# State-space mixer in chunks, followed by a quantised gated feed-forward layer

A Trainium2 kernel in raw Bass, and a series of changes to it. Each change is traced through the code, then its result is given.

The kernel normalises its input, computes per-head step sizes and decays, and then runs 16 bodies (8 head groups by 2 sequences) of 8 channel tiles each. Within a body, TensorE does the projections, chunk scores, states and output products in eight PSUM banks, while VectorE, ScalarE and GpSimd evacuate, gate, square and split values into high and low float32r parts. A feed-forward stage with unpacked integer weights follows. SBUF is reused in layers: the `pre` buffers share space with the later `main` buffers, and the feed-forward buffers share space with all of `main`. Order between engines and DMAs comes only from explicit semaphores and their counts, so each overlay is safe only where a wait covers it.

## The inputs

The reference program's inputs, by name, type and shape:

~~~text
L0_attn_hidden_states: float32 [2, 512, 512]
L0_attn_in_proj_w: float32 [18560, 512]
L0_attn_conv_w: float32 [10240, 1, 4]
L0_attn_conv_b: float32 [10240]
L0_attn_dt_bias: float32 [128]
L0_attn_D: float32 [128]
L0_attn_norm_w: float32 [8192]
L0_attn_out_proj_w: float32 [512, 8192]
L0_ffn_w1: int32 [5504, 64]
L0_ffn_s1: float32 [11008]
L0_ffn_w2: int32 [5504, 64]
L0_ffn_s2: float32 [11008]
L0_ffn_w3: int32 [5504, 64]
L0_ffn_s3: float32 [11008]
~~~

## The kernel

This version passes the check below. Parts that the changes do not touch are left out, as marked.

~~~python
from contextlib import ExitStack
import concourse.bass as bass
from concourse import mybir
ALU = mybir.AluOpType
ACT = mybir.ActivationFunctionType
F32 = mybir.dt.float32
R32 = mybir.dt.float32r
I32 = mybir.dt.int32
P = 128
SEQS, SEQ, DIM = 2, 512, 512
KT = DIM // P
HEADS, HD = 128, 64
GROUPS, CHUNK = 8, 128
INTER = HEADS * HD
GCH = INTER // GROUPS
HALF = GCH // 2
GH = HEADS // GROUPS
NC = SEQ // CHUNK
TT = SEQS * SEQ // P
CONVS = GCH // P + 2
TILES = GCH // P
BODIES = SEQS * GROUPS
NQ = 4
Q_DT, Q_DEC, Q_CS, Q_CD = range(NQ)
EPS = 1e-5
DT_MIN, DT_MAX = 0.001, 100.0
HIDDEN = 1376
MT = HIDDEN // P
MREST = HIDDEN - MT * P
SH = 4
Q_BUFS = (2, 1, 1)
LN_TILES = [(0, 2), (2, 4), (4, 8)]
X_POS = [0, 2, 4, 5, 6, 7, 8, 9]
BC_POS = [1, 3]
class Body:
    def __init__(self, n, seq, group):
        self.n, self.seq, self.group = n, seq, group
    def plus(self, d):
        m = self.seq + d
        if m == self.seq:
            return self
        return Body(self.n + d, m % SEQS, self.group + m // SEQS if m // SEQS else self.group)
    def exists(self):
        return not isinstance(self.n, int) or 0 <= self.n < BODIES
    def is_number(self, n):
        return isinstance(self.n, int) and self.n == n
def at(body, k, d):
    k += d
    return body.plus(k // TILES), k % TILES
def wait(eng, sem, count):
    if isinstance(count, int) and count <= 0:
        return
    eng.wait_ge(sem, count)
FILL, DRAIN = Body(-1, 1, -1), Body(BODIES, 0, GROUPS)
def over_bodies(eng, step, ahead=None, drain=None):
    for n in range(BODIES):
        for k in range(TILES):
# ... lines 58 to 64 left out
def group_exists(group):
    return not isinstance(group, int) or 0 <= group < GROUPS
# ... lines 67 to 74 left out
def out_piece(body, k):
    return [(body.group, k)] if body.seq == 0 and body.exists() else []
def bc_piece(body, k):
    nx = body.plus(1)
    return [(nx, k // 2 - 1)] if k in (2, 4) and nx.exists() else []
def split_mm(pe, dst, terms):
    for i, (a_hi, a_lo, b_hi, b_lo) in enumerate(terms):
        pe.matmul(dst, a_hi, b_hi, start=(i == 0), stop=False)
        pe.matmul(dst, a_hi, b_lo, start=False, stop=False)
        mm = pe.matmul(dst, a_lo, b_hi, start=False, stop=(i == len(terms) - 1))
    return mm
def by_head(ap):
    return ap.rearrange("p (c j d) -> p c j d", j=2, d=HD)
def per_token(hp, q, k, chunks):
    return (hp[:, q, k, :].rearrange("p (j c) -> p c j", j=2)[:, 0:chunks, :].unsqueeze(3)
            .broadcast_to((P, chunks, 2, HD)))
def build(nc, x, w_conv, w_gate, w_out, w_dt, conv_p, norm_p, head_p, consts, w1q, w1s, w3q, w3s,
          w2q, w2s, shifts, out):
    x_t = x.rearrange("b (t p) d -> (b t) p d", p=P)
    out_t = out.rearrange("b (t p) d -> (b t) p d", p=P)
    cs_d = nc.dram_tensor("cs_d", (SEQS, HEADS, SEQ), F32).ap()
    e_d = nc.dram_tensor("e_d", (SEQS, HEADS, SEQ), F32).ap()
    hp_d = nc.dram_tensor("hp_d", (SEQS, P, NQ, GROUPS, TILES, 2 * NC), F32).ap()
    mamba_d = nc.dram_tensor("mamba_d", (TT, P, DIM), F32).ap()
    with ExitStack() as ctx:
        def sem(name):
            return ctx.enter_context(nc.semaphore(name))
        def alloc(stack, name, shape, dt=F32):
            return stack.enter_context(nc.sbuf_tensor(name, [P] + shape, dt))
        sh = alloc(ctx, "sh", [2, SH], I32)
        rstd = alloc(ctx, "rstd", [NC])
        rstd_sum = alloc(ctx, "rstd_sum", [NC])
        neg_half = alloc(ctx, "neg_half", [8])
        one = alloc(ctx, "one", [1])
        nw_all = alloc(ctx, "nw_all", [GROUPS, TILES])
        dc_all = alloc(ctx, "dc_all", [GROUPS, TILES])
        cw_all = alloc(ctx, "cw_all", [GROUPS, CONVS, 5])
        alloc(ctx, "to_line", [40])
        ident = alloc(ctx, "ident", [P])
        mask = alloc(ctx, "mask", [P])
        xn_hi = alloc(ctx, "xn_hi", [KT, SEQS * SEQ], R32)
        xn_lo = alloc(ctx, "xn_lo", [KT, SEQS * SEQ], R32)
        main = ExitStack()
        conv_hi = [alloc(main, f"conv_hi{i}", [KT, P], R32) for i in range(3)]
        conv_lo = [alloc(main, f"conv_lo{i}", [KT, P], R32) for i in range(3)]
        raw_x = alloc(main, "raw_x", [2, DIM])
        raw_b = alloc(main, "raw_b", [DIM])
        raw_g = alloc(main, "raw_g", [DIM])
        raw_o = alloc(main, "raw_o", [DIM])
        z = alloc(main, "z", [3, SEQ])
        b_t = alloc(main, "b_t", [SEQ])
        gate_hi = [alloc(main, f"gate_hi{h}", [KT, HALF], R32) for h in range(2)]
        gate_lo = [alloc(main, f"gate_lo{h}", [KT, HALF], R32) for h in range(2)]
        c_t = alloc(main, "c_t", [2, SEQ])
        xt = alloc(main, "xt", [4, SEQ])
        gm = alloc(main, "gm", [NC, CHUNK])
        b_tok = alloc(main, "b_tok", [NC, P])
        gate = alloc(main, "gate", [4, SEQ])
        lm = [alloc(main, f"lm{i}", [2 * NC, CHUNK]) for i in range(3)]
        hp = [alloc(main, f"hp{h}", [NQ, TILES, 2 * NC]) for h in range(2)]
        pre = ExitStack()
        x_in = alloc(pre, "x_in", [TT, DIM])
        stage = alloc(pre, "stage", [NQ, GROUPS, TILES, 2 * NC])
        wdt_raw = alloc(pre, "wdt_raw", [KT, P])
        wdt_hi = alloc(pre, "wdt_hi", [KT, P], R32)
        qt = [alloc(pre, f"qt{q}", [TT, CHUNK]) for q in range(NQ)]
        ecs = alloc(pre, "ecs", [TT, CHUNK])
        soft = alloc(pre, "soft", [TT, CHUNK])
        wdt_lo = alloc(pre, "wdt_lo", [KT, P], R32)
        heads = alloc(pre, "heads", [3])
        d_row = alloc(pre, "d_row", [P])
        pick = alloc(pre, "pick", [2, P // 2])
        bn = alloc(pre, "bn", [TT, 6])
        mv = alloc(pre, "mv", [TT, 2])
        ln_r = alloc(pre, "ln_r", [TT])
        ones = alloc(pre, "ones", [CHUNK])
        pre.close()
        wout_hi, wout_lo = [], []
        for h in range(2):
            wout_hi.append(alloc(main, f"wout_hi{h}", [4, DIM], R32))
            wout_lo.append(alloc(main, f"wout_lo{h}", [4, DIM], R32))
            if h == 0:
                acc = alloc(main, "acc", [TT, DIM])
        sq = alloc(main, "sq", [SEQ])
        sq_sum = alloc(main, "sq_sum", [SEQ])
        y_hi = alloc(main, "y_hi", [2, SEQ], R32)
        y_lo = alloc(main, "y_lo", [2, SEQ], R32)
        yt = alloc(main, "yt", [2, SEQ])
        ec = [alloc(main, f"ec{i}", [(NC - 1) * CHUNK]) for i in range(2)]
        xdt = alloc(main, "xdt", [NC * P])
        xw = alloc(main, "xw", [(NC - 1) * P])
        state = alloc(main, "state", [NC - 1, P])
        main.close()
        q_raw = [[alloc(ctx, f"q_raw{i}{k}", [DIM], I32) for k in range(Q_BUFS[i])] for i in range(3)]
        q_s = [[alloc(ctx, f"q_s{i}{k}", [DIM]) for k in range(Q_BUFS[i])] for i in range(3)]
        up_hi = [[alloc(ctx, f"up_hi{i}{k}", [KT, P], R32) for k in range(2)] for i in range(2)]
        up_lo = [[alloc(ctx, f"up_lo{i}{k}", [KT, P], R32) for k in range(2)] for i in range(2)]
        w2_hi = alloc(ctx, "w2_hi", [MT + 1, DIM], R32)
        w2_lo = alloc(ctx, "w2_lo", [MT + 1, DIM], R32)
        h_hi = alloc(ctx, "h_hi", [MT + 1, SEQS * SEQ], R32)
        h_lo = alloc(ctx, "h_lo", [MT + 1, SEQS * SEQ], R32)
        fa = alloc(ctx, "fa", [2, DIM])
        fh = alloc(ctx, "fh", [2, DIM])
        bank = [ctx.enter_context(nc.psum_tensor(f"bank{i}", [P, 512], F32)) for i in range(8)]
        ps_a, ps_g, ps_x, ps_y = bank[0:4]
        ps_o = bank[4:8]
        qt_bank = bank[4:8]
        x_in_s = [sem(f"x_in_s{i}") for i in range(TT)]
        ident_in = sem("ident_in")
        small_in = sem("small_in")
        wdt_in = sem("wdt_in")
# ... lines 186 to 204 left out
        hp0_ev = sem("hp0_ev")
        hp_out = sem("hp_out")
        init_p = sem("init_p")
        rawx_in = [sem(f"rawx_in{i}") for i in range(2)]
        rawb_in = sem("rawb_in")
        rawg_in = sem("rawg_in")
        gate0_in = [sem(f"gate0_in{i}") for i in range(4)]
        rawo_in = sem("rawo_in")
        hp_in = [sem(f"hp_in{i}") for i in range(2)]
        row_in = [sem(f"row_in{i}") for i in range(3)]
        ec_in = [sem(f"ec_in{i}") for i in range(2)]
        whi_x, whi_b, whi_g, whi_o = sem("whi_x"), sem("whi_b"), sem("whi_g"), sem("whi_o")
        ws_o = sem("ws_o")
        wlo_x, wlo_b, wlo_g, wlo_o = sem("wlo_x"), sem("wlo_b"), sem("wlo_g"), sem("wlo_o")
        xp_done, bp_done = sem("xp_done"), sem("bp_done")
        tap0_x, tap0_b = sem("tap0_x"), sem("tap0_b")
        taps_x, taps_b = sem("taps_x"), sem("taps_b")
        xs_done, bs_done = sem("xs_done"), sem("bs_done")
        gate_done = sem("gate_done")
        gev_done = sem("gev_done")
        gs_done = sem("gs_done")
        gm_mm, gm_done = sem("gm_mm"), sem("gm_done")
        bt_mm, bt_done = sem("bt_mm"), sem("bt_done")
        ss_mm, rs_done, rv_done = sem("ss_mm"), sem("rs_done"), sem("rv_done")
        tx_done = sem("tx_done")
        xdt_done, xw_done = sem("xdt_done"), sem("xw_done")
        min_done, exp_done, sc_done = sem("min_done"), sem("exp_done"), sem("sc_done")
        yd_done, yo_done = sem("yd_done"), sem("yo_done")
        st_mm, st0_done, st1_done, st_done = sem("st_mm"), sem("st0_done"), sem("st1_done"), sem("st_done")
        y1_done, t0_done, add_done, yg_done = sem("y1_done"), sem("t0_done"), sem("add_done"), sem("yg_done")
        hi_done, lo_done, sq_done, sqa_done = sem("hi_done"), sem("lo_done"), sem("sq_done"), sem("sqa_done")
        o_done = sem("o_done")
        zero_done = sem("zero_done")
        acc_done = sem("acc_done")
        mamba_out = sem("mamba_out")
        q_in = [[sem(f"q_in{i}{k}") for k in range(Q_BUFS[i])] for i in range(3)]
        sh_in = sem("sh_in")
        nib_done = [sem(f"nib_done{i}") for i in range(3)]
        val_done = [sem(f"val_done{i}") for i in range(3)]
        fhi_done = [sem(f"fhi_done{i}") for i in range(3)]
        flo_done = [sem(f"flo_done{i}") for i in range(3)]
        up_done = sem("up_done")
        fs_done = sem("fs_done")
        fm_done = sem("fm_done")
        hhi_done = sem("hhi_done")
        hlo_done = sem("hlo_done")
        dn_done = sem("dn_done")
        g_done = sem("g_done")
        r1_done = sem("r1_done")
        r2_done = sem("r2_done")
        s_in = [sem(f"s_in{i}") for i in range(2)]
        o_out = [sem(f"o_out{i}") for i in range(2)]
        def sums(body):
            return ps_x if body.is_number(BODIES - 1) else ps_g
        half = [slice(NC * b, NC * (b + 1)) for b in range(SEQS)]
        def token_steps(eng, b):
            eng.wait_ge(pa, (N_SOFT + N_EXPS) * b + N_SOFT)
            eng.wait_ge(pd, N_PD * b + 1)
            eng.tensor_tensor(qt[Q_DT][:, half[b], :], qt[Q_DT][:, half[b], :], ecs[:, half[b], :],
                              ALU.add).then_inc(dt_done, 1)
            eng.wait_ge(dt_done, 3 * b + 1)
            eng.tensor_scalar(qt[Q_DT][:, half[b], :], qt[Q_DT][:, half[b], :], DT_MIN, DT_MAX, ALU.max,
                              ALU.min).then_inc(dt_done, 1)
            eng.wait_ge(dt_done, 3 * b + 2)
            eng.tensor_scalar(qt[Q_CD][:, half[b], :], qt[Q_DT][:, half[b], :], heads[:, 2:3], None,
                              ALU.mult).then_inc(dt_done, 1)
        block = ctx.enter_context(nc.Block())
        N_SOFT = 3
        N_EXPS = NC + 1
        N_PD = 1 + NC
        def gate_raw_tile(group, pos):
            return [raw_g[:, :], raw_o[:, :], gate[:, 2, :], gate[:, 3, :]][pos] if group == 0 and pos < 4 else raw_g[:, :]
        def wait_gate_piece(eng, group, pos):
            if group == 0 and pos < 4:
                eng.wait_ge(gate0_in[pos], 16)
            else:
                eng.wait_ge(rawg_in, 16 * (8 * group + pos - 3))
        def z_bc(body, i):
            return xt[:, 3, :] if body.n == 0 and i == 1 else z[:, 2, :]
        def gate_bank(body, k):
            return ps_g if body.exists() else (ps_y if k == 6 else ps_x)
        def wait_hp(eng, body):
            if body.n == 0:
                eng.wait_ge(hp0_ev, NQ)
            else:
                eng.wait_ge(hp_in[body.seq], 16 * (body.group + body.seq))
        def store_out(sp, t):
            sp.wait_ge(r2_done, t + 1)
            h = col_parts(t)[0]
            sp.dma_start(out_t[t][:, h], fh[:, t % 2, h]).then_inc(o_out[t % 2], 16)
# ... lines 295 to 298 left out
            def load_hp(body):
                wait(sp, st_done, TILES * (body.n - 1))
                sp.dma_start(hp[body.seq][:, :, :, :], hp_d[body.seq, :, :, body.group]).then_inc(hp_in[body.seq], 16)
# ... lines 302 to 348 left out
            def load_x(kx):
                wait(sp, wlo_x, kx - 1)
                sp.dma_start(raw_x[:, kx % 2, :], w_conv[0, X_POS[kx]]).then_inc(rawx_in[kx % 2], 16)
            def load_gate(pos):
                if pos < 4:
                    sp.dma_start(gate_raw_tile(0, pos), w_gate[0, pos]).then_inc(gate0_in[pos], 16)
                else:
                    sp.wait_ge(wlo_g, 1 if pos == 4 else pos)
                    sp.dma_start(raw_g[:, :], w_gate[0, pos]).then_inc(rawg_in, 16)
# ... lines 358 to 384 left out
            def load_down(m, m_rows):
                wait(sp, flo_done[2], m)
                sp.dma_start(q_raw[2][0][0:m_rows, :], w2q[bass.ds(m * P, m_rows), :]).then_inc(q_in[2][0], 16)
                sp.dma_start(q_s[2][0][0:m_rows, :], w2s[bass.ds(m * P, m_rows), :]).then_inc(q_in[2][0], 16)
# ... lines 389 to 401 left out
            def load_q(m, k, rows):
                load_up(m, k, rows)
                load_down(m - 1, P)
# ... lines 405 to 420 left out
        def _(pe):
            def fp32_chunks(dst, lhs, rhs, chunks):
                for c in chunks:
                    mm = pe.matmul(dst[:, c * P:(c + 1) * P], lhs(c), rhs(c), start=True, stop=True)
                return mm
            def project_bc(bd, i):
                pe.wait_ge(wlo_b, 2 * bd.n + i + 1)
                t = slice(bd.seq * SEQ, (bd.seq + 1) * SEQ)
                split_mm(pe, ps_g[:, :], [
                    (conv_hi[2][:, q, :], conv_lo[2][:, q, :], xn_hi[:, q, t], xn_lo[:, q, t])
                    for q in range(KT)]).then_inc(bp_done, 1)
# ... lines 432 to 439 left out
            def conv(body, k):
                bd, kx = at(body, k, 3)
                if bd.exists():
# ... lines 443 to 446 left out
                    split_mm(pe, ps_a[:, :], [
                        (conv_hi[kx % 2][:, q, :], conv_lo[kx % 2][:, q, :], xn_hi[:, q, t], xn_lo[:, q, t])
                        for q in range(KT)]).then_inc(xp_done, 1)
            def y_diag(body, k):
                n = TILES * body.n + k
                if body.exists():
# ... lines 453 to 458 left out
                    for c in range(NC):
                        for j in range(2):
                            mm = pe.matmul(ps_y[HD * j:HD * j + HD, c * P:(c + 1) * P],
                                           xdt[:, c * P + HD * j:c * P + HD * j + HD], lm[n % 3][:, NC * j + c, :],
                                           start=True, stop=True)
                    mm.then_inc(yd_done, 1)
                    pe.wait_ge(xw_done, n + 1)
                    if k == 0:
# ... lines 467 to 469 left out
            def gate_mm(body, k):
                nx = body.plus(1)
                bd, kg = at(body, k, 2)
                if bd.exists():
# ... lines 474 to 478 left out
                    if k == 1 and body.exists():
                        wait(pe, rs_done, body.n)
                    if k in (4, 5) and nx.exists():
                        pe.wait_ge(taps_b, 3 * (2 * nx.n + k - 4) + 3)
# ... lines 483 to 486 left out
                    split_mm(pe, gate_bank(body, k)[:, :], [
                        (gate_hi[kg // 4][:, q, o], gate_lo[kg // 4][:, q, o], xn_hi[:, q, t], xn_lo[:, q, t])
                        for q in range(KT)]).then_inc(gate_done, 1)
            def out_mm(body, k):
                n = TILES * body.n + k
                po, ko = at(body, k, -2)
                if po.exists():
# ... lines 494 to 497 left out
                    for c in range(NC):
# ... lines 499 to 504 left out
                        pe.matmul(ps_o[c][:, :], y_hi[:, ko % 2, o], w[1], start=False, stop=False)
                        mm = pe.matmul(ps_o[c][:, :], y_lo[:, ko % 2, o], w[0], start=False, stop=last)
                    mm.then_inc(o_done, 1)
            def extra(body, k):
                nx = body.plus(1)
# ... lines 510 to 518 left out
                    fp32_chunks(ps_g, lambda c: b_t[:, c * P:(c + 1) * P],
                                lambda c: c_t[:, nx.seq, c * P:(c + 1) * P], range(NC)).then_inc(gm_mm, 1)
                if k == 7 and nx.exists():
                    if body.exists():
                        wait(pe, gev_done, TILES * body.n + k + 3)
                    for c in range(NC):
                        mm = pe.transpose(ps_g[:, c * P:(c + 1) * P], b_t[:, c * P:(c + 1) * P], ident[:, :])
                    mm.then_inc(bt_mm, 1)
            def sum_squares(body, k):
                before = body.plus(-1)
                if k == 0 and before.exists():
                    ss = sums(before)
                    if not body.exists():
                        pe.wait_ge(t0_done, TILES * BODIES)
                        up(0, 0, P, 1, 1, 0)
                    if body.exists():
                        wait(pe, gev_done, TILES * body.n + k + 3)
                    else:
                        wait(pe, st_done, TILES * BODIES)
                    if before.is_number(0):
                        pe.wait_ge(init_p, 2)
                    if body.exists():
                        pe.wait_ge(sqa_done, (TILES - 1) * (before.n + 1))
                        for c in range(NC):
                            mm = pe.matmul(ss[:, c:c + 1], sq_sum[:, c * P:(c + 1) * P], one[:, :],
                                           start=True, stop=True)
                    else:
                        pe.wait_ge(sqa_done, (TILES - 1) * BODIES - 1)
                        pe.wait_ge(sq_done, TILES * BODIES)
                        for c in range(NC):
                            o = slice(c * P, (c + 1) * P)
                            pe.matmul(ss[:, c:c + 1], sq_sum[:, o], one[:, :], start=True, stop=False)
                            mm = pe.matmul(ss[:, c:c + 1], sq[:, o], one[:, :], start=False, stop=True)
                    mm.then_inc(ss_mm, 1)
            def turn_x(body, k):
                n = TILES * body.n + k
                bd, k1 = at(body, k, 1)
                if bd.exists():
                    pe.wait_ge(xs_done, TILES * bd.n + k1 + 1)
                    wait(pe, st_done, n + 1)
                    for c in range(NC):
                        mm = pe.transpose(ps_x[:, c * P:(c + 1) * P], xt[:, k1 % 4, c * P:(c + 1) * P], ident[:, :])
                    mm.then_inc(tx_done, 1)
            def step(body, k):
                y_off(body, k)
                conv(body, k)
                if body.is_number(BODIES - 1) and k == 5:
                    gate_mm(body, k)
                    y_diag(body, k)
                    out_mm(body, k)
# ... lines 569 to 592 left out
            def turn(t):
                pe.wait_ge(xn_done, t + 1)
                wait(pe, xnlo_done, t - 3)
                for k in range(KT):
                    mm = pe.transpose(bank[4 + t % 4][:, k * P:(k + 1) * P], x_in[:, t, k * P:(k + 1) * P], ident[:, :])
                mm.then_inc(xnt_done, 1)
            def steps_dt(b, dst):
                t = slice(b * SEQ, (b + 1) * SEQ)
# ... lines 601 to 605 left out
                for k in range(KT):
                    mm = pe.matmul(dst[:, :], wdt_hi[:, k, :], xn_lo[:, k, t], start=False, stop=(k == KT - 1))
                mm.then_inc(dtp_done, 1)
            def turn_q(b):
                for q in range(NQ):
                    for c in range(NC):
                        mm = pe.transpose(qt_bank[q][:, c * P:(c + 1) * P], qt[q][:, NC * b + c, :], ident[:, :])
                    mm.then_inc(qt_tr, 1)
            def second_values():
                pe.wait_ge(wg_done, 4)
                pe.wait_ge(qt_ev, NQ)
                turn_q(1)
            pe.wait_ge(ident_in, 16)
            for _ in range(24):
                pe.transpose(ps_g[:, 0:P], ident[:, :], ident[:, :])
            for t in range(NC):
                turn(t)
# ... lines 623 to 631 left out
            for j in range(2):
                mm = pe.matmul(ps_x[:, HD * j:HD * j + HD], d_row[:, :], pick[:, j, :], start=True, stop=True)
            mm.then_inc(dmm_done, 1)
            extra(FILL, 4)
            conv(FILL, 6)
# ... lines 637 to 650 left out
            def up(m, k, rows, b, i, last=1):
                t = slice(b * SEQ, (b + 1) * SEQ)
                pe.wait_ge(flo_done[i], m + 1)
                wait(pe, fm_done, 2 * m - 2 + b)
                mm = split_mm(pe, bank[4 * k + 2 * b + i][0:rows, :], [
                    (up_hi[i][k][:, kk, 0:rows], up_lo[i][k][:, kk, 0:rows], xn_hi[:, kk, t], xn_lo[:, kk, t])
                    for kk in range(KT)])
                if i == last:
                    mm.then_inc(up_done, 1)
            over_bodies(pe, step)
            pe.wait_ge(rs_done, BODIES)
            up(0, 0, P, 1, 0, 0)
            pe.wait_ge(acc_done, NC * BODIES)
            def tile(m, k, rows):
                for b in range(SEQS):
                    for i in range(2):
                        up(m, k, rows, b, i)
            over_tiles(pe, tile)
            rows = [P] * MT + [MREST]
            for t in range(TT):
# ... lines 671 to 674 left out
                for h in col_parts(t):
                    dst = bank[4 + t % 4] if h.start == 0 else bank[0]
                    for m, r in enumerate(rows):
# ... lines 678 to 681 left out
                        for i, (a, b) in enumerate(((h_hi, w2_hi), (h_hi, w2_lo), (h_lo, w2_hi))):
                            mm = pe.matmul(dst[:, h], a[0:r, m, o], b[0:r, m, h],
                                           start=(m == 0 and i == 0), stop=(m == MT and i == 2))
                    mm.then_inc(dn_done, 1)
        @block.scalar
        def _(act):
# ... lines 688 to 705 left out
            def round_bc(body, k):
                for bd, i in bc_piece(body, k):
                    act.wait_ge(rawb_in, 16 * (2 * bd.n + i + 1))
                    wait(act, bp_done, 2 * bd.n + i)
                    act.activation(conv_hi[2][:, :, :], raw_b[:, :].rearrange("p (k j) -> p k j", k=KT),
                                   ACT.Copy).then_inc(whi_b, 1)
            def round_gate(body, k):
                for group, pos in gate_piece(body, k):
                    wait_gate_piece(act, group, pos)
                    wait(act, gate_done, 2 * TILES * (group - 1) + TILES + (4 if pos < 4 else 8))
                    act.activation(gate_hi[pos // 4][:, pos % 4, :], raw_g[:, :], ACT.Copy).then_inc(whi_g, 1)
            def round_out(body, k):
                for group, pos in out_piece(body, k):
# ... lines 719 to 733 left out
            def weights(body, k):
                round_x(body, k)
                raw_bc(body, k)
                round_bc(body, k)
                round_gate(body, k)
                round_out(body, k)
# ... lines 740 to 750 left out
            def silu_gate(bd, kg):
                m = TILES * bd.n + kg
                act.wait_ge(gev_done, m + 1)
                act.activation(gate[:, kg % 4, :], gate[:, kg % 4, :], ACT.Silu).then_inc(gs_done, 1)
            def silu_x(bd, kx):
                m = TILES * bd.n + kx
                act.wait_ge(taps_x, 3 * m + 3)
                wait(act, y1_done, m - 3)
                act.activation(xt[:, kx % 4, :], z[:, kx % 2, :], ACT.Silu).then_inc(xs_done, 1)
# ... lines 760 to 794 left out
            def late_silu(body, k):
                bd, kx = at(body, k, 3)
                if bd.exists():
                    silu_x(bd, kx)
            def work_b(body, k):
                raw_x_conv(body, k)
                rest(body, k)
# ... lines 802 to 822 left out
            def step(body, k):
                work_a(body, k)
                weights(body, k)
                work_b(body, k)
# ... lines 827 to 832 left out
            def softplus(b, src):
                soft_exp(b, src)
                soft_ln(b)
# ... lines 836 to 844 left out
            def soft_ln(b):
                act.wait_ge(pa, (N_SOFT + N_EXPS) * b + 2)
                act.activation(ecs[:, half[b], :], soft[:, half[b], :], ACT.Ln, bias=1.0).then_inc(pa, 1)
            def send_sums(b):
                act.wait_ge(pd, N_PD * (b + 1))
                act.dma_start(cs_d[b].rearrange("h (c l) -> h c l", c=NC), qt[Q_CS][:, half[b], :]).then_inc(cs_out[b], 16)
# ... lines 851 to 865 left out
            def first_hp():
                for q in range(NQ):
                    act.wait_ge(qt_tr, q + 1)
                    act.activation(hp[0][:, q, :, :].rearrange("p k (j c) -> p c k j", c=NC),
                                   qt_bank[q][:, :].rearrange("p (c g k j) -> p g c k j", c=NC, g=GROUPS, j=2)[:, 0],
                                   ACT.Copy, scale=-1.0 if q == Q_CS else 1.0).then_inc(hp0_ev, 1)
            act.dma_start(ident[:, :], consts[0]).then_inc(ident_in, 16)
            act.wait_ge(x_in_s[NC - 1], 16)
            act.dma_start(heads[:, :], head_p).then_inc(small_in, 16)
# ... lines 875 to 910 left out
            def send_hp(k):
                for b in range(SEQS):
                    if k == 2 * b + 1:
                        act.wait_ge(qt_ev, NQ * (b + 1))
                        act.dma_start(hp_d[b], stage[:, :, :, :, :]).then_inc(hp_out, 16)
# ... lines 916 to 962 left out
            def drain(k):
                if k == 1:
                    unpack(1, 1, 0, P, UP)
# ... lines 966 to 968 left out
            def silus_up(m, k, rows):
                for b in range(SEQS):
                    act.wait_ge(up_done, 2 * m + b + 1)
                    wait(act, fm_done, 2 * m + b - 1)
                    act.activation(fa[0:rows, b, :], bank[4 * k + 2 * b][0:rows, :], ACT.Silu).then_inc(fs_done, 1)
            def hidden(m, k, rows):
                for b in range(SEQS):
                    act.wait_ge(fm_done, 2 * m + b + 1)
                    act.activation(h_hi[0:rows, m, b * SEQ:(b + 1) * SEQ], fh[0:rows, b, :],
                                   ACT.Copy).then_inc(hhi_done, 1)
# ... lines 979 to 990 left out
        def _(dve):
            def taps(bd, pos, dst, src, ready, done, i):
                dve.wait_ge(ready, i + 1)
                for d in range(1, 4):
                    if d > 1:
                        dve.wait_ge(done, 3 * i + d - 1)
                    dve.scalar_tensor_tensor(dst[:, d:SEQ], src[:, 0:SEQ - d], cw_all[:, bd.group, pos, 3 - d:4 - d],
                                             dst[:, d:SEQ], ALU.mult, ALU.add).then_inc(done, 1)
            def mask_gm(body, k):
                n = TILES * body.n + k
# ... lines 1001 to 1011 left out
                    if kr == 0:
                        wait_hp(dve, bd)
                    dve.wait_ge(row_in[m % 3], 16 * (m // 3 + 1))
                    dve.scalar_tensor_tensor(lm[m % 3][:, :, :],
                                             hp[bd.seq][:, Q_CS, kr, :].unsqueeze(2).broadcast_to((P, 2 * NC, CHUNK)),
                                             -1.0, lm[m % 3][:, :, :], ALU.mult, ALU.min).then_inc(min_done, 1)
            def scores(body, k):
                bd, k1 = at(body, k, 1)
                if bd.exists():
                    m = TILES * bd.n + k1
                    dve.wait_ge(exp_done, m + 1)
                    if k1 == 0:
                        dve.wait_ge(gm_done, bd.n + 1)
                    lm_c = lm[m % 3][:, :, :].rearrange("p (j c) l -> p j (c l)", j=2)
                    dve.scalar_tensor_tensor(lm_c, lm_c, 1.0, gm[:, :, :].rearrange("p c l -> p (c l)").unsqueeze(1)
                                             .broadcast_to((P, 2, SEQ)), ALU.mult, ALU.mult).then_inc(sc_done, 1)
            def step(body, k):
                n = TILES * body.n + k
                nx = body.plus(1)
                pv, kp = at(body, k, -1)
                before = body.plus(-1)
                if k == 1 and before.exists():
                    dve.wait_ge(ss_mm, before.n + 1)
                    wait(dve, rv_done, before.n)
                    dve.tensor_scalar(rstd_sum[:, :], sums(before)[:, 0:NC], EPS, None, ALU.add).then_inc(rs_done, 1)
                if body.exists():
                    dve.wait_ge(tx_done, n + 1)
                    if k == 0:
                        wait_hp(dve, body)
                    wait(dve, yd_done, n)
                    dve.tensor_tensor(by_head(xdt[:, :]), by_head(ps_x[:, :]),
                                      per_token(hp[body.seq], Q_DT, k, NC), ALU.mult).then_inc(xdt_done, 1)
                    wait(dve, st_mm, n)
                    dve.tensor_tensor(by_head(xw[:, :]), by_head(ps_x[:, 0:(NC - 1) * P]),
                                      per_token(hp[body.seq], Q_DEC, k, NC - 1), ALU.mult).then_inc(xw_done, 1)
                if pv.exists():
                    dve.wait_ge(yo_done, n)
                    dve.wait_ge(ec_in[kp % 2], 32 * (TILES // 2 * pv.n + kp // 2 + 1))
                    dve.tensor_tensor(ec[kp % 2][:, :], ps_y[:, P:NC * P], ec[kp % 2][:, :], ALU.mult
                                      ).then_inc(t0_done, 1)
                if k == 0 and body.exists():
                    dve.wait_ge(bt_mm, body.n + 1)
                    wait(dve, st_mm, n)
                    dve.tensor_copy(b_tok[:, :, :], ps_g[:, :].rearrange("p (c n) -> p c n", c=NC)
                                    ).then_inc(bt_done, 1)
                mask_gm(body, k)
                if k in (4, 5) and nx.exists():
                    taps(nx, BC_POS[k - 4], z_bc(nx, k - 4), ps_g, tap0_b, taps_b, 2 * nx.n + k - 4)
                if k == 2 and before.exists():
                    dve.wait_ge(rv_done, before.n + 1)
                    dve.wait_ge(o_done, TILES * (before.n + 1))
                    dve.wait_ge(zero_done, 1)
                    wait(dve, acc_done, NC * before.n)
                    for c in range(NC):
                        t = NC * before.seq + c
                        dve.scalar_tensor_tensor(acc[:, t, :], ps_o[c][:, :], rstd[:, c:c + 1], acc[:, t, :],
                                                 ALU.mult, ALU.add).then_inc(acc_done, 1)
                if n == 1:
                    token_steps(dve, 1)
# ... lines 1071 to 1076 left out
                else:
                    smallest(body, k)
                crowded = (k == 2 and before.exists()) or (k in (4, 5) and nx.exists()) or n in (1, 2, 3)
                if not crowded:
                    scores(body, k)
                if body.exists():
# ... lines 1083 to 1085 left out
                    dve.scalar_tensor_tensor(yt[:, k % 2, :], xt[:, k % 4, :], dc_all[:, body.group, k:k + 1], ps_y[:, :],
                                             ALU.mult, ALU.add).then_inc(y1_done, 1)
                if body.exists():
                    dve.wait_ge(st_mm, n + 1)
                    wait(dve, yo_done, n)
                    dve.tensor_copy(state[:, 0, :], ps_x[:, 0:P]).then_inc(st0_done, 1)
                    for c in range(1, NC - 1):
                        dve.wait_ge((st0_done, st1_done)[c - 1], n + 1 if c == 1 else 2 * n + 2)
                        for j in range(2):
                            o = slice(HD * j, HD * j + HD)
                            ins = dve.scalar_tensor_tensor(
                                state[:, c, o], state[:, c - 1, o], hp[body.seq][:, Q_CD, k, NC * j + c:NC * j + c + 1],
                                ps_x[:, c * P + HD * j:c * P + HD * j + HD], ALU.mult, ALU.add)
                            if c == 1:
                                ins.then_inc(st1_done, 1)
# ... lines 1101 to 1108 left out
            def moments(g):
                for t in range(*LN_TILES[g]):
                    dve.wait_ge(x_in_s[t], 16)
                    dve.bn_stats(bn[:, t, :], x_in[:, t, :]).then_inc(bn_done, 1)
            def combine(g):
                first, end = LN_TILES[g]
                for t in range(first, end):
                    dve.wait_ge(bn_done, first + t + 1)
                    dve.bn_aggr(mv[:, t, :], bn[:, t, :]).then_inc(bn_done, 1)
            def norm(g):
                dve.wait_ge(lnr_done, 2 * g + 2)
                for t in range(*LN_TILES[g]):
                    dve.tensor_scalar(x_in[:, t, :], x_in[:, t, :], mv[:, t, 0:1], ln_r[:, t:t + 1], ALU.subtract,
                                      ALU.mult).then_inc(xn_done, 1)
# ... lines 1123 to 1128 left out
            def relu_dt(b, src):
                dve.wait_ge(pa, (N_SOFT + N_EXPS) * b + 1)
                dve.tensor_scalar(qt[Q_DT][:, half[b], :].rearrange("p c l -> p (c l)"), src[:, :],
                                  heads[:, 0:1], 0.0, ALU.add, ALU.max).then_inc(pd, 1)
            def cumulate(b):
                dve.wait_ge(dt_done, 3 * (b + 1))
                for c in range(NC * b, NC * b + NC):
                    dve.tensor_tensor_scan(qt[Q_CS][:, c, :], ones[:, :], qt[Q_CD][:, c, :], 0.0, ALU.mult,
                                           ALU.add).then_inc(pd, 1)
            def stage_hp(b):
                if b:
# ... lines 1140 to 1204 left out
            def ahead(s):
                if s in (5, 6):
                    unpack(0, 0, 0, P, UP[s - 5:s - 4])
            def drain(k):
                if k == 1:
                    unpack(1, 1, 0, P, UP)
# ... lines 1211 to 1219 left out
            for t in range(TT):
                for i, h in enumerate(col_parts(t)):
# ... lines 1222 to 1225 left out
                    dve.scalar_tensor_tensor(fh[:, t % 2, h], fh[:, t % 2, h], 1.0, q_s[t % 2][0][:, h], ALU.mult,
                                             ALU.add).then_inc(r2_done, 1)
        @block.gpsimd
        def _(pool):
            pool.memset(neg_half[:, :], -0.5).then_inc(init_p, 1)
            pool.memset(one[:, :], 1.0).then_inc(init_p, 1)
            def deviation(g):
                t = slice(*LN_TILES[g])
                pool.wait_ge(bn_done, 2 * LN_TILES[g][1])
                pool.tensor_scalar(ln_r[:, t], mv[:, t, 1], EPS, None, ALU.add).then_inc(lnr_done, 1)
                if g == 0:
                    pool.wait_ge(init_p, 1)
# ... lines 1238 to 1246 left out
            def low_x(kx):
                pool.wait_ge(whi_x, kx + 1)
                pool.tensor_tensor(conv_lo[kx % 2][:, :, :], raw_x[:, kx % 2, :].rearrange("p (k j) -> p k j", k=KT),
                                   conv_hi[kx % 2][:, :, :].bitcast(F32), ALU.subtract).then_inc(wlo_x, 1)
            def low_bc(i):
                pool.wait_ge(whi_b, i + 1)
                pool.tensor_tensor(conv_lo[2][:, :, :], raw_b[:, :].rearrange("p (k j) -> p k j", k=KT),
                                   conv_hi[2][:, :, :].bitcast(F32), ALU.subtract).then_inc(wlo_b, 1)
            def split_gate(pos):
                wait_gate_piece(pool, 0, pos)
                pool.tensor_copy(gate_hi[pos // 4][:, pos % 4, :], gate_raw_tile(0, pos)).then_inc(whi_g, 1)
                pool.wait_ge(whi_g, pos + 1)
                pool.tensor_tensor(gate_lo[pos // 4][:, pos % 4, :], gate_raw_tile(0, pos),
                                   gate_hi[pos // 4][:, pos % 4, :].bitcast(F32), ALU.subtract).then_inc(wlo_g, 1)
            def low_y(body, k):
                n = TILES * body.n + k
# ... lines 1263 to 1267 left out
            def step(body, k):
# ... lines 1269 to 1271 left out
                if k == 1 and before.exists():
                    pool.wait_ge(rs_done, before.n + 1)
                    wait(pool, acc_done, NC * before.n)
                    pool.tensor_tensor(rstd[:, :], rstd_sum[:, :], neg_half[:, 0:NC], ALU.pow).then_inc(rv_done, 1)
                if pv.exists():
                    pool.wait_ge(t0_done, n)
# ... lines 1278 to 1285 left out
                if bd.exists():
                    pool.wait_ge(whi_x, TILES * bd.n + kx + 1)
                    pool.tensor_tensor(conv_lo[kx % 2][:, :, :],
                                       raw_x[:, kx % 2, :].rearrange("p (k j) -> p k j", k=KT),
                                       conv_hi[kx % 2][:, :, :].bitcast(F32), ALU.subtract).then_inc(wlo_x, 1)
                if n == 2:
                    weigh(1)
                for bd, i in bc_piece(body, k):
                    pool.wait_ge(whi_b, 2 * bd.n + i + 1)
                    pool.tensor_tensor(conv_lo[2][:, :, :], raw_b[:, :].rearrange("p (k j) -> p k j", k=KT),
                                       conv_hi[2][:, :, :].bitcast(F32), ALU.subtract).then_inc(wlo_b, 1)
                if n == 1:
                    pool.wait_ge(pd, SEQS * N_PD)
                for group, pos in gate_piece(body, k):
                    pool.wait_ge(whi_g, 8 * group + pos + 1)
                    pool.tensor_tensor(gate_lo[pos // 4][:, pos % 4, :], raw_g[:, :],
                                       gate_hi[pos // 4][:, pos % 4, :].bitcast(F32), ALU.subtract).then_inc(wlo_g, 1)
                for group, pos in out_piece(body, k):
                    pool.wait_ge(whi_o, TILES * group + pos + 1)
# ... lines 1305 to 1309 left out
                if pv.exists() and kp > 0 and body.exists():
                    pool.wait_ge(sq_done, n)
                    wait(pool, sqa_done, (TILES - 1) * pv.n + kp - 1)
                    pool.tensor_tensor(sq_sum[:, :], sq_sum[:, :], sq[:, :], ALU.add).then_inc(sqa_done, 1)
                if pv.exists() and not low_first:
                    low_y(body, k)
# ... lines 1316 to 1345 left out
            def ahead(s):
                if s in (5, 6):
                    unpack(0, 0, 0, P, UP[s - 5:s - 4])
            def drain(k):
                if k == 2:
                    unpack(1, 1, 0, P, UP)
# ... lines 1352 to 1361 left out
def up_cols(t, rows):
    return t[:, :].rearrange("p (k j) -> p k j", k=KT)[:, :, 0:rows]
# ... lines 1364 to 1370 left out
def col_parts(t):
    return [slice(0, DIM // 2), slice(DIM // 2, DIM)] if t == TT - 1 else [slice(0, DIM)]
UP, DOWN = (0, 1), (2,)
def staggered(eng, unpack, hidden, early=None):
    if early:
        early(0, 0, P)
# ... lines 1377 to 1393 left out
def kernel(**inputs):
# ... lines 1395 to 1404 left out
    def conv_order(x, b, c, axis):
        parts = np.split(x, 8, axis)
        return np.concatenate([parts[0], b, parts[1], c] + parts[2:], axis)
# ... lines 1408 to 1420 left out
    def up(w, s):
        q = w.reshape(HIDDEN, KT, 64).transpose(2, 1, 0)
        sc = s.reshape(HIDDEN, KT, 2).transpose(2, 1, 0)
        return (np.broadcast_to(q[None], (2, 64, KT, HIDDEN)).reshape(P, KT, HIDDEN),
                np.broadcast_to(sc[:, None], (2, 64, KT, HIDDEN)).reshape(P, KT, HIDDEN))
# ... lines 1426 to 1437 left out
    for name, v in ins.items():
        arrays[name + "_dram"] = v = keep(v)
        args[name] = nc.dram_tensor(name + "_dram", v.shape, mybir.dt.from_np(v.dtype), kind="ExternalInput").ap()
    args["out"] = nc.dram_tensor("out_dram", (SEQS, SEQ, DIM), F32, kind="ExternalOutput").ap()
# ... lines 1442 to 1444 left out
~~~

## The check

Each version is built for the chip and then run in the instruction-level simulator with its race detector on. The run must end, and the outputs must be finite and agree with the reference within bounds. A version can fail by a data race (a PSUM bank conflict among them), a semaphore race, a deadlock, NaN or inf, wrong values, a read of memory that it has not written, or a refusal by the build. The simulator fills memory that was never written with NaN and refuses most reads of bytes that still belong to an earlier tile.

## Change 1, to the kernel above

~~~diff
--- before.py
+++ after.py
@@ -104,6 +104,7 @@
         sh = alloc(ctx, "sh", [2, SH], I32)
         rstd = alloc(ctx, "rstd", [NC])
         rstd_sum = alloc(ctx, "rstd_sum", [NC])
+        tok_sum = alloc(ctx, "tok_sum", [NC])
         neg_half = alloc(ctx, "neg_half", [8])
         one = alloc(ctx, "one", [1])
         nw_all = alloc(ctx, "nw_all", [GROUPS, TILES])
@@ -226,6 +227,7 @@
         gm_mm, gm_done = sem("gm_mm"), sem("gm_done")
         bt_mm, bt_done = sem("bt_mm"), sem("bt_done")
         ss_mm, rs_done, rv_done = sem("ss_mm"), sem("rs_done"), sem("rv_done")
+        red_done = sem("red_done")
         tx_done = sem("tx_done")
         xdt_done, xw_done = sem("xdt_done"), sem("xw_done")
         min_done, exp_done, sc_done = sem("min_done"), sem("exp_done"), sem("sc_done")
@@ -540,8 +542,7 @@
                     if body.exists():
                         pe.wait_ge(sqa_done, (TILES - 1) * (before.n + 1))
                         for c in range(NC):
-                            mm = pe.matmul(ss[:, c:c + 1], sq_sum[:, c * P:(c + 1) * P], one[:, :],
-                                           start=True, stop=True)
+                            mm = pe.transpose(ss[:, c * P:(c + 1) * P], sq_sum[:, c * P:(c + 1) * P], ident[:, :])
                     else:
                         pe.wait_ge(sqa_done, (TILES - 1) * BODIES - 1)
                         pe.wait_ge(sq_done, TILES * BODIES)
@@ -1033,7 +1034,12 @@
                 if k == 1 and before.exists():
                     dve.wait_ge(ss_mm, before.n + 1)
                     wait(dve, rv_done, before.n)
-                    dve.tensor_scalar(rstd_sum[:, :], sums(before)[:, 0:NC], EPS, None, ALU.add).then_inc(rs_done, 1)
+                    if body.exists():
+                        dve.tensor_reduce(tok_sum[:, :], sums(before)[:, :].rearrange("p (c j) -> p c j", c=NC),
+                                          mybir.AxisListType.X, ALU.add).then_inc(red_done, 1)
+                        dve.wait_ge(red_done, before.n + 1)
+                    dve.tensor_scalar(rstd_sum[:, :], tok_sum[:, :] if body.exists() else sums(before)[:, 0:NC], EPS,
+                                      None, ALU.add).then_inc(rs_done, 1)
                 if body.exists():
                     dve.wait_ge(tx_done, n + 1)
                     if k == 0:
~~~

The change replaces the column-sum matmuls of sum_squares, for all bodies but the last, with transposes into all of ps_g, which the vector engine reduces into a new buffer tok_sum. Two things are to be checked: whether ps_g holds no live value in any column between those transposes and rs_done, and whether red_done and rv_done order every write and read of tok_sum.

At `k == 0`, `gate_mm` puts gate tile 8·body.n + 2 in ps_g. `wait(pe, gev_done, TILES * body.n + k + 3)` then holds the transposes until that tile has left the bank, since `silu_gate` counts tile m as m + 1. Four transposes of 128 columns fill all 512, and `ss_mm` rises on the last. The next gate matmul into ps_g, at `k == 1`, first passes `wait(pe, rs_done, body.n)`, where body.n is before.n + 1. No live column is overwritten.

The reduction raises `red_done` once per body, and `dve.wait_ge(red_done, before.n + 1)` stands between its write and the `tensor_scalar` read. The Trainium skill ("VectorE: DVE Perf Modes") says program order alone does not protect such a read. `rs_done` rises on that reader, so it also covers the read of the bank.

Before the next reduction comes `wait(dve, rv_done, before.n)`. The pool raises `rv_done` only after `rs_done`, so the earlier read of tok_sum is over. The drain step reads ps_x and skips tok_sum. Every access is ordered.

Verdict: it passes the check.

Result: the version passed the check.

## Change 2, to the kernel above

~~~diff
--- before.py
+++ after.py
@@ -115,16 +115,31 @@
         xn_hi = alloc(ctx, "xn_hi", [KT, SEQS * SEQ], R32)
         xn_lo = alloc(ctx, "xn_lo", [KT, SEQS * SEQ], R32)
         main = ExitStack()
-        conv_hi = [alloc(main, f"conv_hi{i}", [KT, P], R32) for i in range(3)]
-        conv_lo = [alloc(main, f"conv_lo{i}", [KT, P], R32) for i in range(3)]
+        def shift(name):
+            alloc(main, name, [8])
+        conv_hi, conv_lo = [], []
+        for i in range(3):
+            if i == 1:
+                shift("sh_ch")
+            conv_hi.append(alloc(main, f"conv_hi{i}", [KT, P], R32))
+        for i in range(3):
+            if i < 2:
+                shift(f"sh_cl{i}")
+            conv_lo.append(alloc(main, f"conv_lo{i}", [KT, P], R32))
         raw_x = alloc(main, "raw_x", [2, DIM])
         raw_b = alloc(main, "raw_b", [DIM])
         raw_g = alloc(main, "raw_g", [DIM])
         raw_o = alloc(main, "raw_o", [DIM])
         z = alloc(main, "z", [3, SEQ])
         b_t = alloc(main, "b_t", [SEQ])
-        gate_hi = [alloc(main, f"gate_hi{h}", [KT, HALF], R32) for h in range(2)]
-        gate_lo = [alloc(main, f"gate_lo{h}", [KT, HALF], R32) for h in range(2)]
+        gate_hi, gate_lo = [], []
+        for h in range(2):
+            shift(f"sh_gh{h}")
+            gate_hi.append(alloc(main, f"gate_hi{h}", [KT, HALF], R32))
+        for h in range(2):
+            shift(f"sh_gl{h}")
+            gate_lo.append(alloc(main, f"gate_lo{h}", [KT, HALF], R32))
+        shift("sh_c")
         c_t = alloc(main, "c_t", [2, SEQ])
         xt = alloc(main, "xt", [4, SEQ])
         gm = alloc(main, "gm", [NC, CHUNK])
@@ -141,6 +156,7 @@
         ecs = alloc(pre, "ecs", [TT, CHUNK])
         soft = alloc(pre, "soft", [TT, CHUNK])
         wdt_lo = alloc(pre, "wdt_lo", [KT, P], R32)
+        alloc(pre, "sh_h", [40])
         heads = alloc(pre, "heads", [3])
         d_row = alloc(pre, "d_row", [P])
         pick = alloc(pre, "pick", [2, P // 2])
@@ -152,12 +168,15 @@
         wout_hi, wout_lo = [], []
         for h in range(2):
             wout_hi.append(alloc(main, f"wout_hi{h}", [4, DIM], R32))
+            shift(f"sh_o{h}")
             wout_lo.append(alloc(main, f"wout_lo{h}", [4, DIM], R32))
+            shift(f"sh_p{h}")
             if h == 0:
                 acc = alloc(main, "acc", [TT, DIM])
         sq = alloc(main, "sq", [SEQ])
         sq_sum = alloc(main, "sq_sum", [SEQ])
         y_hi = alloc(main, "y_hi", [2, SEQ], R32)
+        shift("sh_y")
         y_lo = alloc(main, "y_lo", [2, SEQ], R32)
         yt = alloc(main, "yt", [2, SEQ])
         ec = [alloc(main, f"ec{i}", [(NC - 1) * CHUNK]) for i in range(2)]
~~~

The change inserts unused spacers among the conv, gate, wout and y buffers and before c_t, and one of forty floats before heads. Two things are to be checked: whether the load of q_raw[1][0] follows the last matmul reading any conv_hi[1] words it covers, and whether wout_lo[0] is written only when any stage words it covers have been sent to hp_d.

`conv` reads `conv_hi[kx % 2]` up to tile 7 of body 15. With sh_ch, conv_hi[1] lies at words 520 to 1032 of main, and q_raw[1][0] at 1024 to 1536, so eight words are shared. That overlap concerns the feed-forward loads at the end of the bodies. The second place comes up in body 0, so it is met first.

Counted from x_in, stage starts at word 4096. wout_hi[0] takes 2048 words, sh_o0 eight, and wout_lo[0] 2056 to 4104. The last eight words of its row 3 are therefore `stage[:, 0, 0, 0, :]`.

`out_piece` gives the pool row 3 in body 0 at k = 3, behind `pool.wait_ge(whi_o, TILES * group + pos + 1)`, a count of 4. `send_hp` starts its second send of all of stage at k = 3, once `qt_ev` is 8, and that read ends when `hp_out` reaches 32. `whi_o` counts rounded weight rows and says nothing of `hp_out` reaching 32. Row 3 lands on filled words not yet sent, so the send reads stage where the bytes belong to wout_lo[0].

Verdict: it reads memory that it has not written, or goes out of bounds.

Result: the version read memory that it had not written, or went out of bounds.

~~~text
RuntimeError: Attempt to read data for sbuf tensor stage (id: 54) accessed memory that's potentially conflicting with
  - wout_lo0 (line 103, 
~~~

## Change 3, to the kernel above

This one passes the check and is taken as given; later changes start from it.

~~~diff
--- before.py
+++ after.py
@@ -115,8 +115,17 @@
         xn_hi = alloc(ctx, "xn_hi", [KT, SEQS * SEQ], R32)
         xn_lo = alloc(ctx, "xn_lo", [KT, SEQS * SEQ], R32)
         main = ExitStack()
-        conv_hi = [alloc(main, f"conv_hi{i}", [KT, P], R32) for i in range(3)]
-        conv_lo = [alloc(main, f"conv_lo{i}", [KT, P], R32) for i in range(3)]
+        def shift(name):
+            alloc(main, name, [8])
+        conv_hi, conv_lo = [], []
+        for i in range(3):
+            if i == 1:
+                shift("sh_ch")
+            conv_hi.append(alloc(main, f"conv_hi{i}", [KT, P], R32))
+        for i in range(3):
+            if i < 2:
+                shift(f"sh_cl{i}")
+            conv_lo.append(alloc(main, f"conv_lo{i}", [KT, P], R32))
         raw_x = alloc(main, "raw_x", [2, DIM])
         raw_b = alloc(main, "raw_b", [DIM])
         raw_g = alloc(main, "raw_g", [DIM])
@@ -134,6 +143,7 @@
         hp = [alloc(main, f"hp{h}", [NQ, TILES, 2 * NC]) for h in range(2)]
         pre = ExitStack()
         x_in = alloc(pre, "x_in", [TT, DIM])
+        alloc(pre, "sh_st", [8])
         stage = alloc(pre, "stage", [NQ, GROUPS, TILES, 2 * NC])
         wdt_raw = alloc(pre, "wdt_raw", [KT, P])
         wdt_hi = alloc(pre, "wdt_hi", [KT, P], R32)
@@ -141,6 +151,7 @@
         ecs = alloc(pre, "ecs", [TT, CHUNK])
         soft = alloc(pre, "soft", [TT, CHUNK])
         wdt_lo = alloc(pre, "wdt_lo", [KT, P], R32)
+        alloc(pre, "sh_h", [40])
         heads = alloc(pre, "heads", [3])
         d_row = alloc(pre, "d_row", [P])
         pick = alloc(pre, "pick", [2, P // 2])
@@ -152,12 +163,15 @@
         wout_hi, wout_lo = [], []
         for h in range(2):
             wout_hi.append(alloc(main, f"wout_hi{h}", [4, DIM], R32))
+            shift(f"sh_o{h}")
             wout_lo.append(alloc(main, f"wout_lo{h}", [4, DIM], R32))
+            shift(f"sh_p{h}")
             if h == 0:
                 acc = alloc(main, "acc", [TT, DIM])
         sq = alloc(main, "sq", [SEQ])
         sq_sum = alloc(main, "sq_sum", [SEQ])
         y_hi = alloc(main, "y_hi", [2, SEQ], R32)
+        shift("sh_y")
         y_lo = alloc(main, "y_lo", [2, SEQ], R32)
         yt = alloc(main, "yt", [2, SEQ])
         ec = [alloc(main, f"ec{i}", [(NC - 1) * CHUNK]) for i in range(2)]
~~~

## Change 4, on top of change 3

~~~diff
--- before.py
+++ after.py
@@ -132,8 +132,14 @@
         raw_o = alloc(main, "raw_o", [DIM])
         z = alloc(main, "z", [3, SEQ])
         b_t = alloc(main, "b_t", [SEQ])
-        gate_hi = [alloc(main, f"gate_hi{h}", [KT, HALF], R32) for h in range(2)]
-        gate_lo = [alloc(main, f"gate_lo{h}", [KT, HALF], R32) for h in range(2)]
+        gate_hi, gate_lo = [], []
+        for h in range(2):
+            shift(f"sh_gh{h}")
+            gate_hi.append(alloc(main, f"gate_hi{h}", [KT, HALF], R32))
+        for h in range(2):
+            shift(f"sh_gl{h}")
+            gate_lo.append(alloc(main, f"gate_lo{h}", [KT, HALF], R32))
+        shift("sh_c")
         c_t = alloc(main, "c_t", [2, SEQ])
         xt = alloc(main, "xt", [4, SEQ])
         gm = alloc(main, "gm", [NC, CHUNK])
@@ -143,7 +149,6 @@
         hp = [alloc(main, f"hp{h}", [NQ, TILES, 2 * NC]) for h in range(2)]
         pre = ExitStack()
         x_in = alloc(pre, "x_in", [TT, DIM])
-        alloc(pre, "sh_st", [8])
         stage = alloc(pre, "stage", [NQ, GROUPS, TILES, 2 * NC])
         wdt_raw = alloc(pre, "wdt_raw", [KT, P])
         wdt_hi = alloc(pre, "wdt_hi", [KT, P], R32)
@@ -151,7 +156,6 @@
         ecs = alloc(pre, "ecs", [TT, CHUNK])
         soft = alloc(pre, "soft", [TT, CHUNK])
         wdt_lo = alloc(pre, "wdt_lo", [KT, P], R32)
-        alloc(pre, "sh_h", [40])
         heads = alloc(pre, "heads", [3])
         d_row = alloc(pre, "d_row", [P])
         pick = alloc(pre, "pick", [2, P // 2])
~~~

The change adds spacers around the gate_hi and gate_lo buffers and before c_t, and removes sh_st and sh_h from pre. Two things are to be checked: whether wout_lo[0] is written only when any stage words it covers have been sent to hp_d, and whether y_hi[:, 0] is written only after the last read of any heads and d_row words it covers.

Counted from x_in, stage starts at word 4096 once sh_st is gone, and wout_lo[0] runs from 2056 to 4104. Its row 3 covers eight words of stage. `out_piece` gives that row to step k = 3 of body 0, the k at which `send_hp` starts the second send. This is a fault too, but it lies two steps after the one below.

Without sh_h, heads starts at 13824. The wout buffers with four spacers, acc, sq and sq_sum take 13344 words, so y_hi[:, 0] runs from 13344 to 13856, over heads and the start of d_row. d_row is read by one pair of PE matmuls before `extra(FILL, 4)`, ahead of the bodies.

heads is read later. In step n = 1 the vector engine raises `t0_done` to 1 for tile 0, and only further down runs `token_steps(dve, 1)`, whose third instruction reads `heads[:, 2:3]`. The pool takes tile 0 on at `pool.wait_ge(t0_done, n)`, ahead of its own `pool.wait_ge(pd, SEQS * N_PD)`. Tile 0 therefore reaches y_hi[:, 0] unordered with that read, which is a data race.

Verdict: it fails with a data race.

Result: the version failed with a data race.

~~~text
RaceCondition: Single-core race (core 0)
WRITE(y_hi) without proper synchronization with prior op READ(heads) which is DVE instruction #87, but this WRITE is only synchronized with DVE instructions through #84.
Prior Instruction I-16557 : DVE TensorScalarPtr wait:S[dt_done]>=5 out=[dt.float32@qt3_set+512:[[1024, 128], [1, 512]]] in=[dt.float32@qt0_set+512:[[1024, 128], [1, 512]], dt.float32@heads_set+2:[[3, 128], [1, 1]]] op0=AluOpType.mult reverse0=False op1=AluOpType.bypass reverse1=False apply_transpose=False is_tensor_scalar_addr=False is_scalar_tensor_tensor=False is_tensor_tensor_scan=False negate_second_output=False  update:S[dt_done]++1
[cut]
~~~

## Change 5, on top of change 3

~~~diff
--- before.py
+++ after.py
@@ -143,7 +143,6 @@
         hp = [alloc(main, f"hp{h}", [NQ, TILES, 2 * NC]) for h in range(2)]
         pre = ExitStack()
         x_in = alloc(pre, "x_in", [TT, DIM])
-        alloc(pre, "sh_st", [8])
         stage = alloc(pre, "stage", [NQ, GROUPS, TILES, 2 * NC])
         wdt_raw = alloc(pre, "wdt_raw", [KT, P])
         wdt_hi = alloc(pre, "wdt_hi", [KT, P], R32)
@@ -151,7 +150,6 @@
         ecs = alloc(pre, "ecs", [TT, CHUNK])
         soft = alloc(pre, "soft", [TT, CHUNK])
         wdt_lo = alloc(pre, "wdt_lo", [KT, P], R32)
-        alloc(pre, "sh_h", [40])
         heads = alloc(pre, "heads", [3])
         d_row = alloc(pre, "d_row", [P])
         pick = alloc(pre, "pick", [2, P // 2])
@@ -163,15 +161,12 @@
         wout_hi, wout_lo = [], []
         for h in range(2):
             wout_hi.append(alloc(main, f"wout_hi{h}", [4, DIM], R32))
-            shift(f"sh_o{h}")
             wout_lo.append(alloc(main, f"wout_lo{h}", [4, DIM], R32))
-            shift(f"sh_p{h}")
             if h == 0:
                 acc = alloc(main, "acc", [TT, DIM])
         sq = alloc(main, "sq", [SEQ])
         sq_sum = alloc(main, "sq_sum", [SEQ])
         y_hi = alloc(main, "y_hi", [2, SEQ], R32)
-        shift("sh_y")
         y_lo = alloc(main, "y_lo", [2, SEQ], R32)
         yt = alloc(main, "yt", [2, SEQ])
         ec = [alloc(main, f"ec{i}", [(NC - 1) * CHUNK]) for i in range(2)]
~~~

The change removes the spacers sh_st, sh_h, sh_y and those around the wout buffers, leaving only the ones among conv_hi and conv_lo. Two things are to be checked: whether y_hi[:, 0] covers no word of heads that token_steps still has to read, and whether h_hi and h_lo are written only after the stores to mamba_d of the acc rows they cover.

Counted from x_in, pre is 13312 words up to wdt_lo, and heads starts at 13824. The wout buffers, acc, sq and sq_sum are 8192 + 4096 + 1024 = 13312, so y_hi[:, 0] ends at 13824 and covers wdt_lo alone. heads falls under y_hi[:, 1], which is for tile 1. That tile passes `pool.wait_ge(t0_done, n)` with n = 2, and the vector engine raises that count in step 2, after `token_steps(dve, 1)` in step 1. No word of heads is lost early.

With 24 words of conv spacers, acc starts at word 29720 of main. h_hi runs from 19456 to 30720 and h_lo on to 41984, in 512-word halves. Each acc row puts 488 words in one half and 24 in the next.

In the version it starts from, acc starts at 29736, with 472 and 40 words in the same two halves. Each half of h_hi or h_lo meets exactly the acc rows it met there. The diff edits no wait, and acc is added row by row, so the order behind the stores to mamba_d covers every shared word.

Verdict: it passes the check.

Result: the version passed the check.

## Change 6, on top of change 3

~~~diff
--- before.py
+++ after.py
@@ -143,7 +143,6 @@
         hp = [alloc(main, f"hp{h}", [NQ, TILES, 2 * NC]) for h in range(2)]
         pre = ExitStack()
         x_in = alloc(pre, "x_in", [TT, DIM])
-        alloc(pre, "sh_st", [8])
         stage = alloc(pre, "stage", [NQ, GROUPS, TILES, 2 * NC])
         wdt_raw = alloc(pre, "wdt_raw", [KT, P])
         wdt_hi = alloc(pre, "wdt_hi", [KT, P], R32)
~~~

The change removes the unused eight-float buffer sh_st, so that stage follows x_in directly and every later pre buffer moves down. Two things are to be checked: whether acc is zeroed only after turn_q has read any qt[Q_DEC] words it covers, and whether wout_lo[0] is written only when any stage words it covers have been filled and sent to hp_d.

Counted from x_in, qt[Q_DEC] now starts at word 8192 and acc runs from 4112 to 8208. The 16 shared words lie in chunk 0, which `turn_q(0)` reads. In the version it starts from, acc already covers all of qt[Q_DT], whose chunks 4 to 7 are read by `turn_q(1)`, later on the in-order PE. The zeroing is thus behind `turn_q(0)` too, and this place holds.

stage now starts at 4096. wout_hi[0] takes 2048 words and sh_o0 eight, so wout_lo[0] ends at 4104, and the last eight words of its row 3 are `stage[:, 0, 0, 0, :]`. The pool takes row 3 in body 0 at k = 3, after `whi_o` reaches 4.

`send_hp` starts the second send at k = 3, once `qt_ev` is 8. The Trainium skill ("DMA: Bandwidth & Descriptors") lets only the full completion count mark a transfer done, here `hp_out` at 32. `whi_o` counts rounded weights instead. The row overwrites filled words before they are sent, and the send then reads bytes belonging to wout_lo[0].

Verdict: it reads memory that it has not written, or goes out of bounds.

Result: the version read memory that it had not written, or went out of bounds.

~~~text
RuntimeError: Attempt to read data for sbuf tensor stage (id: 49) accessed memory that's potentially conflicting with
  - wout_lo0 (line 103, 
~~~

## Change 7, on top of change 3

~~~diff
--- before.py
+++ after.py
@@ -132,8 +132,14 @@
         raw_o = alloc(main, "raw_o", [DIM])
         z = alloc(main, "z", [3, SEQ])
         b_t = alloc(main, "b_t", [SEQ])
-        gate_hi = [alloc(main, f"gate_hi{h}", [KT, HALF], R32) for h in range(2)]
-        gate_lo = [alloc(main, f"gate_lo{h}", [KT, HALF], R32) for h in range(2)]
+        gate_hi, gate_lo = [], []
+        for h in range(2):
+            shift(f"sh_gh{h}")
+            gate_hi.append(alloc(main, f"gate_hi{h}", [KT, HALF], R32))
+        for h in range(2):
+            shift(f"sh_gl{h}")
+            gate_lo.append(alloc(main, f"gate_lo{h}", [KT, HALF], R32))
+        shift("sh_c")
         c_t = alloc(main, "c_t", [2, SEQ])
         xt = alloc(main, "xt", [4, SEQ])
         gm = alloc(main, "gm", [NC, CHUNK])
@@ -171,7 +177,6 @@
         sq = alloc(main, "sq", [SEQ])
         sq_sum = alloc(main, "sq_sum", [SEQ])
         y_hi = alloc(main, "y_hi", [2, SEQ], R32)
-        shift("sh_y")
         y_lo = alloc(main, "y_lo", [2, SEQ], R32)
         yt = alloc(main, "yt", [2, SEQ])
         ec = [alloc(main, f"ec{i}", [(NC - 1) * CHUNK]) for i in range(2)]
~~~

The change adds spacers around the gate_hi and gate_lo buffers and before c_t, and removes sh_y between y_hi and y_lo. Two things are to be checked: whether up_lo[1][1], w2_hi and w2_lo are written only after the last reads of the main buffers they now cover, and whether y_hi and y_lo cover no pre buffer still in use when first written.

up_lo[1][1] lies at words 7680 to 8192 of main, w2_hi ends at 13824 and w2_lo at 19456, all in 512-word slots. The spacers move gate_hi[0] from 7704 to 7712, gate_lo[1] from 13848 to 13880, and c_t, xt and gm by 40 words. Their rows stood 24 words past a slot boundary in the version it starts from, and stand 32 to 64 past the same boundaries now.

Both figures are below 128, so only the last 128-word chunk of a row crosses into the next slot, as it did there. Every slot meets the same chunks. The diff edits no wait, so the order that protected each pair covers the moved words.

Counted from x_in, y_hi stays at 13344, since sh_y came after it. y_hi[:, 0] ends at 13856, short of heads at 13872. y_hi[:, 1], for tile 1, follows `pool.wait_ge(pd, SEQS * N_PD)`, a count of 10 reached after the last scan on ones. y_lo starts at 14368, and pre ends by 14336 even with heads rounded up to eight words. Nothing live is covered.

Verdict: it passes the check.

Result: the version passed the check.
